# A change to a kernel

A Trainium2 kernel in raw Bass. Each change is traced through the code before it is run; then its result is given, and at the end why.

## The inputs

From the reference program:

~~~python
kernel_name = 'mk_gps_d1_gnn_r8_819f4f'
~~~

The reference program's inputs, by name, type and shape:

~~~text
x: float32 [6250, 256]
src: int32 [100000]
dst: int32 [100000]
L0_gnn_Wq: float32 [256, 256]
L0_gnn_Wk: float32 [256, 256]
L0_gnn_Wv: float32 [256, 256]
L0_gnn_Wo: float32 [256, 256]
L0_gnn_gamma: float32 [256]
L0_gnn_beta: float32 [256]
L0_mix_Wqkv: float32 [256, 768]
L0_mix_Wout: float32 [256, 256]
L0_mix_gamma: float32 [256]
L0_ffn_attention_mask: float32 [8, 1, 1, 512]
L0_ffn_wr: float32 [256, 1]
L0_ffn_br: float32 [1]
L0_ffn_w1: float32 [256, 1024]
L0_ffn_b1: float32 [1024]
L0_ffn_w2: float32 [1024, 256]
L0_ffn_b2: float32 [256]
~~~

## The kernel

This version passes the check below. Parts that the changes do not touch are left out, as marked.

~~~python
from contextlib import ExitStack
import numpy as np
import concourse.bass as bass
from concourse import mybir
F32 = mybir.dt.float32
BF16 = mybir.dt.bfloat16
I32 = mybir.dt.int32
ALU = mybir.AluOpType
ACT = mybir.ActivationFunctionType
AX = mybir.AxisListType.X
P = 128
N, D = 6250, 256
E = 100000
HEADS, DH = 8, 32
FF = 4 * D
NB = -(-N // P)
# ... lines 17 to 19 left out
GROUP = 16
QUADS = GROUP // 4
STEPS = -(-(TILES + NB - 1) // GROUP) * GROUP
TURNS = STEPS // GROUP
SROWS = -(-STEPS // P)
# ... lines 25 to 29 left out
HW = DH + 1
AW = HEADS * HW
KVW = D + AW
# ... lines 33 to 38 left out
class Tally:
    def __init__(self, eng, sem):
        self.eng, self.sem, self.base, self.n, self.turn, self.per = eng, sem, 0, 0, None, 0
# ... lines 42 to 44 left out
    def inc(self, ins):
        ins.then_inc(self.sem, 1)
# ... lines 47 to 49 left out
    def link(self, ins):
        self.inc(ins)
        self.wait()
# ... lines 53 to 72 left out
        self.real = not isinstance(i, int) or 0 <= self.b < NB
# ... lines 74 to 83 left out
def need(eng, sem, value):
    if not isinstance(value, int) or value > 0:
        eng.wait_ge(sem, value)
def step_values(nc, m, engine, table, at, n, top):
    return nc.values_load_multi_w_load_instructions(
        m.TAB[table:table + 1, ds(at, n)], engines=bass.OrderedEngineSet([engine]), min_val=0, max_val=top,
        skip_runtime_bounds_check_because="made from a sum of NB - 1 comparisons")[1]
def prepare_phase(nc, m, a):
    X = m.arena[:, 0:NB * D].rearrange("p (b c) -> p b c", b=NB)
    take = Carver(m.arena, NB * D)
    by_step = lambda v: v.rearrange("p (r e) -> p r e", r=SROWS)
    ENDI, ENDF = take(SROWS, I32), take(SROWS)
    BELOW = take(SROWS * NB).rearrange("p (r b) -> p r b", r=SROWS)
    CUT, BLK, START = take(NB), take(NB), take(NB)
    SID, BF, TF, OFF = (take(SROWS) for _ in range(4))
    THIRD = [take(SROWS) for _ in range(3)]
    TI = take(SROWS, I32)
    TABF = take(TABS * SROWS).rearrange("p (k r) -> p k r", k=TABS)
    TABI = take(P, I32)
    PADI = take(P, I32)
    PASSED = take(SROWS * NB).rearrange("p (r b) -> p r b", r=SROWS)
    DROW, SROW, KEY, MASK, MASK2 = (by_step(take(SROWS * P)) for _ in range(5))
    DINT, SINT = (by_step(take(SROWS * P, I32)) for _ in range(2))
    RELB = by_step(take(SROWS * P // 2, BF16))
    EN = by_step(take(SROWS * 3))
    G = by_step(take(SROWS * 3 * GROUP))
    REF = by_step(take(SROWS * 4))
    BEFORE = by_step(take(SROWS * 3))
    CARRY, RELC = BEFORE[:, :, 1], take(SROWS)
# ... lines 113 to 115 left out
    CT = by_step(take(SROWS * CW))
    BNST = take(6 * NB).rearrange("p (b k) -> p b k", b=NB)
    pair = lambda n: take(2 * n).rearrange("p (u c) -> p u c", u=2)
    XN = take(3 * D).rearrange("p (u c) -> p u c", u=3)
    three = lambda n: take(3 * n).rearrange("p (u c) -> p u c", u=3)
    MK, MV, KV = (pair(n) for n in (D, D, KVW))
    QM, XB = three(D), three(D)
    XT = pair(D).rearrange("p u (k t) -> p u k t", k=2)
    QR = take(2 * HEADS).rearrange("p (s h) -> p s h", s=2)
    TOP, TOPT = take(D), take(2)
    DIAG = take(D).rearrange("p (k c) -> p k c", k=2)
    assert take.at <= m.arena.shape[1]
    last1 = lambda v: v.rearrange("p (r o) -> p r o", o=1)
# ... lines 129 to 134 stand in the diff
        PX = ctx.enter_context(nc.psum_tensor("PX", [P, 2, 512], F32))
        PP = ctx.enter_context(nc.psum_tensor("PP", [P, 2, 6 * D], F32))
        wp_in, w_in, e_in, rows_in, end_set, end_in = (sem(n) for n in ("wp_in", "w_in", "e_in", "rows_in", "end_set", "end_in"))
# ... lines 138 to 143 left out
            "ends_known", "ends_out", "ends_back", "chunk_known", "chunk_out"))
        pad_made, x_zeroed, rows_placed = sem("pad_made"), sem("x_zeroed"), sem("rows_placed")
        xn_made, turned, xt_made, done = (sem(n) for n in ("p_xn", "p_turned", "p_xt", "p_done"))
# ... lines 147 to 153 stand in the diff
        block = ctx.enter_context(nc.Block())
        real = lambda b: 0 <= b < NB
        first_row = 9
        @block.sync
        def _(sp):
# ... lines 159 to 177 left out
            def tables(s):
                if s == 6:
                    sp.wait_ge(tab_made, 1)
                    sp.dma_start(m.tab_d[:, :], TABI[0:TABS * SROWS, :]).then_inc(tab_out, 16)
# ... lines 182 to 186 left out
                if 0 <= s - 12 < SROWS:
# ... lines 188 to 191 left out
                if 0 <= s - 14 < SROWS:
# ... lines 193 to 201 left out
                    sp.wait_ge(tab_out, 16)
                    sp.dma_start(m.TAB[:, :], m.tab_d[:, :].rearrange("(k r) p -> k (r p)", k=TABS)).then_inc(tab_out, 16)
# ... lines 204 to 210 stand in the diff
                    sp.wait_ge(xn_made, s + 1)
                    sp.dma_start(m.xn_d[s * P:(s + 1) * P, :], XN[:, s % 3, :]).then_inc(xn_out[s % 3], 16)
                b = s - 1
                if real(b):
                    u = b % 2
                    sp.wait_ge(kv_copied, b + 1)
# ... lines 217 to 233 stand in the diff
            for u in range(3):
                last = 16 * len(range(u, NB, 3))
                sp.wait_ge(xn_out[u], last)
                sp.wait_ge(xb_out[u], last)
                sp.wait_ge(qs_out[u], last)
# ... lines 239 to 245 stand in the diff
            pool.wait_ge(pad_made, 1)
            nc.gpsimd.memset(PADI[0:1, :], NB * P).then_inc(pad_made, 1)
            nc.gpsimd.iota(SID, pattern=[[P, SROWS]], base=0, channel_multiplier=1,
# ... lines 249 to 253 left out
            nc.gpsimd.memset(m.ident[:, :], 0.0).then_inc(made, 1)
            nc.gpsimd.memset(m.ones[:, :], 1.0).then_inc(made, 1)
# ... lines 256 to 264 left out
            nc.gpsimd.affine_select(out=m.ident[:, :], in_=m.ident[:, :], compare_op=ALU.not_equal, fill=1.0,
# ... lines 266 to 270 left out
            for r in range(SROWS):
                for k, (out, rows) in enumerate(((DINT, m.dst_rows), (SINT, m.src_rows))):
                    nc.gpsimd.indirect_dma_start(
                        out=out[:, r, :], out_offset=None, in_=rows[:, :],
                        in_offset=bass.IndirectOffsetOnAxis(ap=TI[:, r:r + 1], axis=0)).then_inc(rows_in, 16)
            pool.wait_ge(w_in, 16 * 9)
            for b in range(NB):
                if b % each == 0:
                    pool.wait_ge(x_in[b // each], 32 if b // each == PARTS - 1 else 16)
# ... lines 280 to 285 stand in the diff
            one = lambda v: v.rearrange("(o p) -> o p", o=1)
            act.dma_start(m.dst_rows[0:FULL, :], a.dst[0:cut].rearrange("(t p) -> t p", p=P)).then_inc(e_in, 16)
# ... lines 288 to 291 left out
            act.dma_start(one(m.dst_rows[FULL, ELAST:P]), PADI[0:1, 0:P - ELAST]).then_inc(e_in, 16)
            act.dma_start(one(m.src_rows[FULL, ELAST:P]), PADI[1:2, 0:P - ELAST]).then_inc(e_in, 16)
# ... lines 294 to 302 stand in the diff
            ):
                act.dma_start(out, src, allow_slow_non_contiguous=True).then_inc(wp_in, 16)
# ... lines 305 to 314 left out
            def root(g):
                act.wait_ge(spread_set, 1)
                act.wait_ge(stat_var, each * (g + 1))
# ... lines 318 to 351 stand in the diff
            pe.wait_ge(counted, 1)
            pe.wait_ge(made, 12)
# ... lines 354 to 359 stand in the diff
                    u = b % 2
                    if b == 0:
# ... lines 362 to 365 left out
                    need(pe, xt_made, b - 1)
                    if 2 <= b - first_row < SROWS + 2:
                        pe.wait_ge(rows_placed, b - first_row - 1)
                    for k in range(2):
                        ins = nc.tensor.transpose(PX[:, u, k * P:(k + 1) * P], XN[:, b % 3, k * P:(k + 1) * P], m.ident[:, :])
                    r = b - first_row
                    if 0 <= r < SROWS:
                        n = min(P, STEPS - r * P)
                        pe.wait_ge(rel_known, 1)
                        for k, rows in enumerate((DROW, SROW)):
                            ins = nc.tensor.transpose(PX[:, u, D + k * P:D + k * P + n], rows[0:n, r, :], m.ident[0:n, 0:n])
                    ins.then_inc(turned, 1)
                b = s - 1
                if real(b):
                    u = b % 2
# ... lines 381 to 401 stand in the diff
            wide = [P, SROWS, NB]
            nc.vector.memset(m.eps[:, :], EPS).then_inc(spread_set, 1)
            nc.vector.memset(ENDI, 4 * NB * P).then_inc(end_set, 1)
            nc.vector.memset(X[:, NB - 1, :], 0.0).then_inc(x_zeroed, 1)
            nc.vector.memset(KV[:, :, D:KVW].rearrange("p u (h w) -> p u h w", w=HW)[:, :, :, DH], 1.0).then_inc(ones_set, 1)
            t.inc(nc.vector.memset(TOP, -BIG))
# ... lines 408 to 412 left out
            nc.vector.tensor_reduce(CUT, BELOW.rearrange("p r b -> p b r"), AX, ALU.add).then_inc(counted, 1)
            dve.wait_ge(counted, 2)
            t.link(nc.vector.tensor_tensor(CUT, PX[:, 0, 0:NB], BLK, ALU.add))
            t.link(nc.vector.tensor_tensor(PASSED, last1(SID).broadcast_to(wide), block_row(CUT), ALU.is_ge))
            t.link(nc.vector.tensor_reduce(BF, PASSED[:, :, 1:NB], AX, ALU.add))
# ... lines 418 to 421 left out
            for k in range(3):
                t.inc(nc.vector.tensor_reduce(THIRD[k], PASSED[:, :, 3 - k:NB:3], AX, ALU.add))
# ... lines 424 to 426 left out
            t.inc(nc.vector.tensor_scalar(TABF[:, TAB_Q, :], BF, 1.0, float(AW), ALU.add, ALU.mult))
# ... lines 428 to 431 left out
            t.link(nc.vector.scalar_tensor_tensor(out=TABF[:, TAB_SHUT, :], in0=BF, scalar=4.0 * AW, in1=THIRD[2],
# ... lines 433 to 447 left out
            nc.vector.tensor_copy(TABI[0:TABS * SROWS, :], PX[0:TABS * SROWS, 1, 0:P]).then_inc(tab_made, 1)
            head = lambda x: x.rearrange("p (h d) -> p h d", h=HEADS)
            over = lambda x: x.rearrange("p (h o) -> p h o", o=1).broadcast_to([P, HEADS, DH])
# ... lines 451 to 460 left out
            def normal(b):
# ... lines 462 to 465 left out
                need(dve, turned, b - 2)
                nc.vector.tensor_scalar(XN[:, u, :], X[:, b, :], m.stat[:, b, 0:1], m.rstd[:, b:b + 1],
                                        ALU.subtract, ALU.mult).then_inc(xn_made, 1)
# ... lines 469 to 474 stand in the diff
                                               in1=over(QR[:, 1, :]), op0=ALU.mult, op1=ALU.mult).then_inc(q_made, 1)
            def tops(b):
                u = b % 2
# ... lines 478 to 487 stand in the diff
                nc.vector.tensor_tensor(TOP[0:n, :], TOP[0:n, :], MK[0:n, u, :], ALU.max).then_inc(maxed, 1)
            def place(r):
                u, n = (first_row + r) % 2, min(P, STEPS - r * P)
                dve.wait_ge(turned, first_row + r + 1)
                dve.wait_ge(xt_made, first_row + r + 1)
                t.inc(nc.vector.tensor_copy(m.REL[:, r * P:r * P + n], PX[:, u, D:D + n]))
                nc.vector.tensor_copy(m.SRC[:, r * P:r * P + n], PX[:, u, D + P:D + P + n]).then_inc(rows_placed, 1)
            def rows_known():
                dve.wait_ge(rows_in, 32 * SROWS)
                t.inc(nc.vector.tensor_copy(SROW, SINT))
                t.link(nc.vector.tensor_copy(KEY, DINT))
                t.link(nc.vector.tensor_tensor(DROW, KEY, last1(OFF).broadcast_to([P, SROWS, P]), ALU.add))
# ... lines 500 to 513 left out
            def neighbours():
                dve.wait_ge(ends_back, 32 * SROWS)
# ... lines 516 to 520 left out
                for k in range(4):
                    t.inc(nc.vector.tensor_tensor(
                        CT[:, :, EQ0 + k * 2 * GROUP:EQ0 + (k + 1) * 2 * GROUP].rearrange("p r (e x) -> p r e x", e=2), keys,
                        REF[:, :, k:k + 1].rearrange("p r (o e) -> p r o e", o=1).broadcast_to([P, SROWS, 2, GROUP]),
                        ALU.not_equal))
                t.inc(nc.vector.tensor_tensor(CT[:, :, EQC0:EQC0 + 4], REF, BEFORE[:, :, 1:2].broadcast_to([P, SROWS, 4]),
# ... lines 527 to 531 left out
            def pairs():
                t.link(nc.vector.tensor_tensor(CT[:, :, XA0:XA0 + P], m.iota_row[:, :].rearrange("p (o n) -> p o n", o=1)
                                               .broadcast_to([P, SROWS, P]), last1(RELC).broadcast_to([P, SROWS, P]), ALU.is_equal))
                nc.vector.tensor_scalar(CT[:, :, XA0:XA0 + P], CT[:, :, XA0:XA0 + P], SIGN, IS1, ALU.mult,
# ... lines 536 to 542 stand in the diff
                    spreads(s // 5 + 1)
                if s % 5 == 3 and s // 5 + 1 < PARTS:
                    invert(s // 5 + 1)
# ... lines 546 to 555 left out
                if 0 <= s - first_row - 1 < SROWS:
                    place(s - first_row - 1)
                if s == 23:
                    neighbours()
                if s == 24:
# ... lines 561 to 574 stand in the diff
    RING = m.arena[:, 0:SLOTS * KVW].rearrange("p (s c) -> p s c", s=SLOTS)
    take = Carver(m.arena, SLOTS * KVW)
    spare = Carver(m.WP.rearrange("p k n -> p (k n)"))
    OHT = take(2 * 8 * P).rearrange("p (h j e) -> p h j e", h=2, j=8)
    OH = take(2 * 8 * P).rearrange("p (h j n) -> p h j n", h=2, j=8)
    REL = take(8 * P, BF16).rearrange("p (h j e) -> p h j e", h=2, j=8)
    ZERO = take(AW // 2, BF16)
    RAW, YM, AWAY, AT = take(4), take(HEADS), take(1), take(8)
    assert take.at <= m.arena.shape[1]
    CT = spare(3 * XA0).rearrange("p (u w) -> p u w", u=3)
    XA = spare(P)
    MK, KX = spare(D), spare(D)
    MV = spare(2 * P + 2).rearrange("p (k w) -> p k w", k=2)
    SUM = spare(2 * P + 2).rearrange("p (k w) -> p k w", k=2)
    SC, TOP, EXI = spare(P), spare(P), spare(P + 1)
# ... lines 590 to 593 left out
    assert spare.at <= 12 * D
    late = Carver(m.arena)
    CTX, CTXT = (late(2 * P).rearrange("p (k c) -> p k c", k=2) for _ in range(2))
    SAME, RDEN = late(P), late(2)
    MIX = NB
    with ExitStack() as ctx:
        sem = lambda n: m.sem(n)
        PQ = ctx.enter_context(nc.psum_tensor("PQ", [P, 2, 2 * BANK], F32))
# ... lines 602 to 604 left out
        PS_EX, PS_CTX = PS_SC, PS[:, 168:168 + 2 * P + 2]
        rel_in = [sem(f"e_rel{h}") for h in range(2)]
        hot_t = [sem(f"e_hott{h}") for h in range(2)]
        kv_in = [sem(f"e_kv{k}") for k in range(3 * QUADS)]
# ... lines 609 to 652 left out
        def _(sp):
# ... lines 654 to 662 left out
            def load_key(i):
                sp.dma_start(MK, m.mk_d[ds(i * P, P), :]).then_inc(mk_in, 16)
            def load_value(i):
                sp.dma_start(MV[:, :, 0:P], m.mv_d[ds(i * P, P), :].rearrange("p (k c) -> p k c", k=2)).then_inc(mv_in, 16)
            def turn(i, k, u):
                if at_most(i, TURNS - 2):
# ... lines 669 to 673 left out
                if at_most(i, TURNS - 2):
                    sp.wait_ge(apart, i * 4 + 4)
                    load_rel(i + 1, 1)
                if at_least(i, 2) and at_most(i, TURNS - 2):
                    sp.wait_ge(subbed, i - 1)
                    load_chunk(i + 1, (u + 1) % 3)
                if at_least(i, 1) and at_most(i, TURNS - 1):
# ... lines 681 to 695 left out
        def _(pool):
            def turn(i, k, u):
                for q in range(QUADS):
# ... lines 699 to 701 left out
                    for j in range(4 * q, 4 * q + 4):
                        nc.gpsimd.indirect_dma_start(
# ... lines 704 to 710 stand in the diff
            for g in range(P // DH):
                pool.wait_ge(same, g + 1)
                nc.gpsimd.memset(SAME[g * DH:(g + 1) * DH, g * DH:(g + 1) * DH], 1.0).then_inc(same, 1)
        @block.scalar
        def _(act):
            def hots_t(i, q):
# ... lines 717 to 722 left out
                nc.scalar.activation(OHT[:, h, a:a + 4, :], OHT[:, h, a:a + 4, :], ACT.Relu, scale=-1.0,
                                     bias=m.ones[:, 0:1]).then_inc(hot_t[h], 1)
            def places(c):
                need(act, hot_b, c * 2)
                nc.scalar.activation(AT, m.REL[:, ds(c * GROUP + 8, 8)], ACT.Copy, scale=-1.0).then_inc(placed, 1)
# ... lines 728 to 733 left out
            def hots(c, q):
                act.wait_ge(spaced, c * 8 + (4 * q - 4))
                a = 4 * (q - 2)
                nc.scalar.activation(OH[:, 1, a:a + 4, :], OH[:, 1, a:a + 4, :], ACT.Relu, scale=-1.0,
                                     bias=m.ones[:, 0:1]).then_inc(hot_b, 1)
            def ends_of(c, q):
                return step_values(nc, m, mybir.EngineType.Activation, TAB_SHUT, c * GROUP + 4 * q, 4, NB * AW * 4)
            def close(c, s, w):
                need(act, stepped, c * GROUP + s)
                need(act, shut, c * GROUP + s)
                nc.scalar.activation(m.QA[:, ds(w // 4, AW)], PA[:, ds(bank(w % 4), AW)], ACT.Copy).then_inc(shut, 1)
            def weights(c):
                act.wait_ge(subbed, c + 1)
                nc.scalar.activation(EXI, EXI, ACT.Exp, scale=SCALE).then_inc(exped, 1)
            def key_weights(c):
                act.wait_ge(k_sub, c + 1)
                nc.scalar.activation(KX, KX, ACT.Exp).then_inc(k_exp, 1)
# ... lines 751 to 810 left out
            nc.scalar.activation(m.QA[:, NB * AW:(NB + 1) * AW], PA[:, (NB - 1) % 3 * BANK:(NB - 1) % 3 * BANK + AW],
                                 ACT.Copy).then_inc(shut, 1)
        @block.tensor
        def _(pe):
            def expand(i, q, j, start):
# ... lines 816 to 818 left out
                ins = nc.tensor.matmul(PQ[:, q % 2, j * D:(j + 1) * D], OHT[:, q // 2, 4 * (q % 2) + j, :],
                                       m.QA[:, ds(start, D)], start=True, stop=True)
                if j == 3:
                    ins.then_inc(q_out, 1)
# ... lines 823 to 861 left out
            def turn_scores(c):
# ... lines 863 to 866 left out
                nc.tensor.transpose(PS_SC, SC, m.ident[:, :]).then_inc(sc_turned, 1)
# ... lines 868 to 878 left out
            def context(i):
# ... lines 880 to 884 left out
                for k in range(2):
                    ins = nc.tensor.matmul(PS_CTX[:, k * (P + 1):(k + 1) * (P + 1)], KX[0:n, k * P:(k + 1) * P], MV[0:n, k, :],
                                           start=True, stop=True)
                ins.then_inc(ctx_out, 1)
# ... lines 889 to 913 left out
            for k in range(3):
                nc.tensor.matmul(PA[:, k * BANK:k * BANK + AW], ZERO[0:1, 0:P], ZERO[0:1, 0:AW], start=True, stop=False,
# ... lines 916 to 922 left out
            for k in range(2):
                ins = nc.tensor.transpose(PQ[:, 0, k * P:(k + 1) * P], CTX[:, k, :], m.ident[:, :])
            ins.then_inc(ctx_turned, 1)
            pe.wait_ge(ctxt_made, 1)
            for k in range(2):
                ins = nc.tensor.matmul(PQ[:, 1, k * D:(k + 1) * D], CTXT[:, k, :], m.Wout[:, k, :], start=True, stop=True)
            ins.then_inc(m_made, 1)
        @block.vector
        def _(dve):
            def hots(c):
                need(dve, stepped, c * GROUP - 8)
                nc.vector.tensor_tensor(OH[:, 0, :, :], m.iota_row[:, :].rearrange("p (o n) -> p o n", o=1).broadcast_to([P, 8, P]),
                                        m.REL[:, ds(c * GROUP, 8)].rearrange("p (j o) -> p j o", o=1).broadcast_to([P, 8, P]),
# ... lines 936 to 942 stand in the diff
                dve.wait_ge(mulled, i * 4 + (q + 1))
                if q == 0:
                    need(dve, sc_turned, i)
                nc.vector.tensor_reduce(SC.rearrange("p (h j) -> p j h", h=HEADS)[:, 4 * q:4 * q + 4, :],
                                        quad(u, q)[:, :, 0:D].rearrange("p j (h d) -> p j h d", d=DH), AX, ALU.add).then_inc(scored, 1)
            def weigh(c, u, q):
# ... lines 949 to 951 left out
                values = quad(u, q)[:, :, D:KVW].rearrange("p j (h w) -> p j h w", w=HW)
                nc.vector.tensor_tensor(values, values, PS_EX.rearrange("p (h j o) -> p j h o", h=HEADS, o=1)[:, 4 * q:4 * q + 4, :, :]
                                        .broadcast_to([P, 4, HEADS, HW]), ALU.mult).then_inc(v_mulled, 1)
            def context_key(i):
                dve.wait_ge(mk_in, i * 16 + 16)
                need(dve, ctx_out, i)
                nc.vector.tensor_tensor(KX, MK, m.TOPB[:, :], ALU.subtract).then_inc(k_sub, 1)
# ... lines 959 to 962 left out
            def local_top(t, c, k, u):
# ... lines 964 to 966 left out
                t.link(nc.vector.tensor_tensor_scan(TOP, cut[:, 0:P], PS_SC, -BIG, ALU.add, ALU.max))
                t.link(nc.vector.tensor_tensor_scan(TOP[:, ::-1], cut[:, 1:P + 1][:, ::-1], TOP[:, ::-1], -BIG, ALU.add, ALU.max))
                nc.vector.tensor_tensor(ENDS, m.diag[:, :].rearrange("p (o x) -> p o x", o=1).broadcast_to([P, 2, GROUP]),
                                        TOP[:, 0:P:P - 1].rearrange("p (e o) -> p e o", o=1).broadcast_to([P, 2, GROUP]),
                                        ALU.mult).then_inc(ends_made, 1)
            def whole_top(t, c, u):
# ... lines 973 to 977 left out
                t.link(nc.vector.tensor_reduce(RAW, SPREAD, AX, ALU.max))
                t.link(nc.vector.scalar_tensor_tensor(out=TOPS[:, u, :], in0=CT[:, u, EQC0:EQC0 + 4], scalar=carried, in1=RAW,
                                                      op0=ALU.add, op1=ALU.max))
                t.link(nc.vector.tensor_tensor_scan(TOP, cut[:, 0:P], TOP, TOPS[:, u, 0:1], ALU.add, ALU.max))
# ... lines 982 to 1062 left out
            dve.wait_ge(same, P // DH + 1)
# ... lines 1064 to 1070 left out
def output_phase(nc, m, a):
# ... lines 1072 to 1074 left out
    QI, NI, XB, BASE = (ring(4, D) for _ in range(4))
    AI, YG, YX = (ring(3, D) for _ in range(3))
    ATQ = ring(3, 2 * D)
# ... lines 1078 to 1081 left out
    WM, MEAN = take(2 * D).rearrange("p (k c) -> p k c", k=2), take(2)
    AHEAD = 3
    with ExitStack() as ctx:
        sem = lambda n: m.sem(n)
        four = lambda n: [m.sem(f"{n}{u}") for u in range(4)]
        PT = ctx.enter_context(nc.psum_tensor("POT", [P, 3, 512], F32))
        PO = ctx.enter_context(nc.psum_tensor("POO", [P, 4, 512], F32))
        q_in, n_in, xb_in, base_out = four("o_qin"), four("o_nin"), four("o_xbin"), four("o_baseout")
        shares, centred, at_made, turned, at_copied, o_made = (sem(n) for n in (
            "o_shares", "o_centred", "o_at", "o_turned", "o_copied", "o_made"))
        squared, rooted, inverted, scaled, summed, x1_made, spread = (sem(n) for n in (
# ... lines 1093 to 1099 left out
        def _(sp):
            def load(b):
                need(sp, turned, b - 3)
                sp.dma_start(QI[:, b % 4, :], m.qs_d[b * P:(b + 1) * P, :]).then_inc(q_in[b % 4], 16)
# ... lines 1104 to 1145 left out
        def _(act):
            def copy(b):
                act.wait_ge(turned, b + 1)
                need(act, o_made, b - 2)
                nc.scalar.activation(ATQ[:, b % 3, :], PT[:, b % 3, :], ACT.Copy).then_inc(at_copied, 1)
# ... lines 1151 to 1185 left out
        def _(pe):
            def turn(b):
# ... lines 1188 to 1192 left out
                for k in range(2):
                    ins = nc.tensor.transpose(PT[:, b % 3, k * P:(k + 1) * P], AI[:, b % 3, k * P:(k + 1) * P], m.ident[:, :])
                ins.then_inc(turned, 1)
            def mix(b):
# ... lines 1197 to 1205 left out
                for k in range(2):
                    ins = nc.tensor.matmul(PO[:, b % 4, D:2 * D], ATQ[:, b % 3, D + k * P:D + (k + 1) * P], WM[:, k, :],
                                           start=(k == 0), stop=(k == 1))
                ins.then_inc(o_made, 1)
# ... lines 1210 to 1215 left out
        def _(dve):
# ... lines 1217 to 1244 left out
            def stats(b):
                dve.wait_ge(x1_made, b + 1)
                t.link(nc.vector.bn_stats(BST[:, b % 2, :], X1(b)))
                nc.vector.bn_aggr(VAR[:, (b + AHEAD) % 6, 0:2], BST[:, b % 2, :]).then_inc(spread, 1)
# ... lines 1249 to 1272 left out
def feed_forward_phase(nc, m, a):
    KT = -(-KEEP // P)
# ... lines 1275 to 1278 left out
    WK = m.arena[:, 17000:29800]
    take, spot = Carver(m.arena), Carver(m.arena, 17000)
    HOT = take(NB * P).rearrange("p (b q) -> p b q", b=NB)
    LIST = take(NB * 2 * KT).rearrange("p (b k t) -> p b k t", b=NB, k=2)
    XG, BG, TMP, RES = (take(4 * D).rearrange("p (b c) -> p b c", b=4) for _ in range(4))
    W1 = spot(2 * FF).rearrange("p (k n) -> p k n", k=2)
    W2 = spot(2 * FF).rearrange("p (c n) -> p c n", c=8)
    HT = WK[:, 4096:4096 + 8 * 512].rearrange("p (c t) -> p c t", c=8)
    XT = WK[:, 4096 + 4096:4096 + 4096 + 1024].rearrange("p (k t) -> p k t", k=2)
    S = [WK[:, 4096 + 5120 + 64 * k:4096 + 5120 + 64 * k + NB] for k in range(9)]
# ... lines 1289 to 1296 left out
    with ExitStack() as ctx:
        sem = lambda n: m.sem(n)
        PH = ctx.enter_context(nc.psum_tensor("PFH", [P, 4, 512], F32))
        PY = ctx.enter_context(nc.psum_tensor("PFY", [P, 2, 512], F32))
        PX = ctx.enter_context(nc.psum_tensor("PFX", [P, 2, 512], F32))
        PS, PL = PX[:, 0, :], PX[:, 1, :]
# ... lines 1303 to 1306 left out
        h_made, h_act, y_made, y_taken, done, passed = (sem(n) for n in (
# ... lines 1308 to 1317 left out
        def _(pool):
            def gather(out, source, index, signal):
                nc.gpsimd.indirect_dma_start(out=out, out_offset=None, in_=source,
                                             in_offset=bass.IndirectOffsetOnAxis(ap=index, axis=0)).then_inc(signal, 16)
# ... lines 1322 to 1328 left out
            def gather_base(i, b, first):
                if b == 0:
                    pool.wait_ge(ib, i + 1)
                if not first:
                    pool.wait_ge(done, i * 4 + b - 3)
                pool.sem_inc(passed, 1)
                gather(BG[:, b, :], a.out[:, :], IB[:, b:b + 1], b_in[b])
            def scatter(i, b, n):
                if b == 0:
                    pool.wait_ge(iz, i + 1)
                pool.wait_ge(done, i * 4 + b + 1)
                pool.sem_inc(passed, 1)
                nc.gpsimd.indirect_dma_start(
                    out=a.out[:, :], out_offset=bass.IndirectOffsetOnAxis(ap=IS[0:n, b:b + 1], axis=0),
                    in_=RES[0:n, b, :], in_offset=None).then_inc(out_done[b], 16)
# ... lines 1344 to 1360 left out
        def _(act):
            def copy_x(i, n):
                act.wait_ge(x_turned, i + 1)
                for k in range(2):
                    nc.scalar.activation(XT[:, k, 0:n], PX[:, k, 0:n], ACT.Copy).then_inc(x_copied, 1)
# ... lines 1366 to 1382 left out
        def _(pe):
            with pe.Fori(0, 8) as r:
                pe.wait_ge(counted, r + 1)
                nc.tensor.matmul(PS[:, 0:DIGIT - 1], m.ones[:, :], COUNT, start=True, stop=True).then_inc(total, 1)
# ... lines 1387 to 1389 left out
            nc.tensor.matmul(PS[:, 192:192 + NB], m.ones[:, :], TIE, start=True, stop=True).then_inc(tied, 1)
            pe.wait_ge(kept, 1)
            nc.tensor.matmul(PS[:, 256:256 + NB], m.upper[:, :], SEL, start=True, stop=True)
            nc.tensor.matmul(PS[:, 320:320 + NB], m.ones[:, :], SEL, start=True, stop=True).then_inc(ranked, 1)
            for b in range(NB):
                if b % 7 == 0:
                    pe.wait_ge(hot, b // 7 + 1)
                ins = nc.tensor.matmul(PL[:, 0:2 * KT], HOT[:, b, :], LIST[:, b, :, :].rearrange("p k t -> p (k t)"),
                                       start=(b == 0), stop=(b == NB - 1))
            ins.then_inc(listed, 1)
            def turn(i, n):
                for b in range(n):
                    pe.wait_ge(x_in[b], (i + 1) * 16)
                    for k in range(2):
                        ins = nc.tensor.transpose(PX[:, k, b * P:(b + 1) * P], XG[:, b, k * P:(k + 1) * P], m.ident[:, :])
                ins.then_inc(x_turned, 1)
            def hidden(i, n, first):
                pe.wait_ge(x_copied, i * 2 + 2)
                for c in range(8):
                    if c >= 4 or not first:
                        pe.wait_ge(h_act, i * 8 + c - 3)
                    for k in range(2):
                        ins = nc.tensor.matmul(PH[:, c % 4, 0:n], W1[:, k, c * P:(c + 1) * P], XT[:, k, 0:n],
                                               start=(k == 0), stop=(k == 1))
                    ins.then_inc(h_made, 1)
            def out(i, n, first):
                pe.wait_ge(h_act, i * 8 + 8)
                for b in range(n):
                    if b >= 2 or not first:
                        pe.wait_ge(y_taken, i * 4 + b - 1)
                    for c in range(8):
                        ins = nc.tensor.matmul(PY[:, b % 2, 0:D], HT[:, c, b * P:(b + 1) * P], W2[:, c, :],
                                               start=(c == 0), stop=(c == 7))
                    ins.then_inc(y_made, 1)
# ... lines 1424 to 1439 left out
        def _(dve):
# ... lines 1441 to 1458 left out
            def search(key, base):
# ... lines 1460 to 1462 left out
                with dve.Fori(0, 4) as r:
# ... lines 1464 to 1468 left out
                    nc.vector.tensor_reduce(COUNT, CMP, AX, ALU.add).then_inc(counted, 1)
# ... lines 1470 to 1530 left out
            def finish(i, b, first):
                k = i * 4 + b
                dve.wait_ge(y_made, k + 1)
                if not first:
                    dve.wait_ge(done, k - 3)
# ... lines 1536 to 1540 left out
                nc.vector.scalar_tensor_tensor(out=RES[:, b, :], in0=TMP[:, b, :], scalar=FOUND[:, 1, ds(k, 1)],
                                               in1=BG[:, b, :], op0=ALU.mult, op1=ALU.add).then_inc(done, 1)
# ... lines 1543 to 1556 left out
def build_program(nc, a):
    m = Mem()
    with ExitStack() as ctx:
        sb = lambda n, shape, dt=F32: ctx.enter_context(nc.sbuf_tensor(n, shape, dt))
        m.QA = sb("block_rows", [P, (NB + 1) * AW])
        m.arena = sb("arena", [P, SLOTS * KVW + 5280])
        m.WP = sb("w_project", [P, 2, 6 * D])
        m.Wo, m.Wout, m.Wmix = sb("w_o", [P, 2, D]), sb("w_out", [P, 2, D]), sb("w_mix", [P, 2, D])
        m.rows = sb("row_vectors", [P, 5, D])
        m.REL, m.SRC = sb("relative", [P, STEPS]), sb("source", [P, STEPS], I32)
        m.TAB = sb("step_tables", [TABS, SALL], I32)
        m.ident, m.ones, m.upper = sb("ident", [P, P]), sb("ones", [P, P]), sb("upper", [P, P])
# ... lines 1569 to 1579 left out
        m.kv_d = dram("kv_rows", [NB * P, KVW])
        m.mk_d, m.mv_d, m.xn_d, m.xb_d, m.qs_d, m.xn2_d = (dram(n, [NB * P, D]) for n in (
            "mix_k_rows", "mix_v_rows", "xn_rows", "xb_rows", "mix_q_rows", "xn2_rows"))
        for phase in (prepare_phase, edge_phase, output_phase, feed_forward_phase):
            used = []
            m.sem = lambda name: used.append(nc.alloc_semaphore(name)) or used[-1]
# ... lines 1586 to 1604 left out
~~~

## The check

Each version is built for the chip and then run in the instruction-level simulator with its race detector on. The run must end, and the outputs must be finite and agree with the reference within bounds. A version can fail by a data race, a semaphore race, a deadlock, NaN or inf, wrong values, a read of memory that it has not written, or a refusal by the build. The simulator fills memory that was never written with NaN and refuses most reads of bytes that still belong to an earlier tile.

## Change 1, to the kernel above

~~~diff
--- before.py
+++ after.py
@@ -129,6 +129,11 @@
     FULL = TILES - 1
     PARTS = 7
     each = NB // PARTS
+    TAIL = NB - 7
+    XTT = m.arena[:, 33 * D:40 * D].rearrange("p (u k t) -> p u k t", u=7, k=2)
+    xt = lambda b: XT[:, b % 2, :, :] if b < TAIL else XTT[:, b - TAIL, :, :]
+    FIRST = m.arena[:, 0:GROUP * KVW].rearrange("p (s c) -> p s c", s=GROUP)
+    assert GROUP * KVW <= 33 * D
     with ExitStack() as ctx:
         sem = lambda n: m.sem(n)
         three_sems = lambda n: [m.sem(f"{n}{u}") for u in range(3)]
@@ -147,7 +152,8 @@
         mv_copied, kv_copied, mk_copied, maxed = (sem(n) for n in ("p_mv", "p_kv", "p_mk", "p_max"))
         q_sub, q_exp, q_made = (sem(n) for n in ("p_qsub", "p_qexp", "p_qmade"))
         xn_out = [sem(f"p_xno{u}") for u in range(3)]
-        kv_out, mix_out = ([m.sem(f"{n}{u}") for u in range(2)] for n in ("p_kvo", "p_mixo"))
+        kv_out, mk_out, mv_out = ([m.sem(f"{n}{u}") for u in range(2)] for n in ("p_kvo", "p_mko", "p_mvo"))
+        kv_made, mk_made, mv_made, first_in = (sem(n) for n in ("p_kvm", "p_mkm", "p_mvm", "p_first"))
         xb_out, qs_out = (three_sems(n) for n in ("p_xbo", "p_qso"))
         xb_made, ones_set = sem("p_xb"), sem("p_ones")
         top_turned, diag_made, spread = (sem(n) for n in ("p_topt", "p_diag", "p_spread"))
@@ -204,7 +210,16 @@
                 if s == 28:
                     sp.wait_ge(chunk_known, 1)
                     sp.dma_start(m.chunk_d[:, :].rearrange("(r p) w -> p r w", p=P), CT).then_inc(chunk_out, 16)
-            for s in range(NB + 4):
+            def store_value(b):
+                sp.wait_ge(mv_copied, b + 1)
+                sp.dma_start(m.mv_d[b * P:(b + 1) * P, :], MV[:, b % 2, :]).then_inc(mv_out[b % 2], 16)
+            def store_key(b):
+                sp.wait_ge(mk_copied, b + 1)
+                sp.dma_start(m.mk_d[b * P:(b + 1) * P, :], MK[:, b % 2, :]).then_inc(mk_out[b % 2], 16)
+            def store_query(b):
+                sp.wait_ge(q_made, b + 1)
+                sp.dma_start(m.qs_d[b * P:(b + 1) * P, :], QM[:, b % 3, :]).then_inc(qs_out[b % 3], 16)
+            for s in range(NB + 3):
                 if s % 4 == 1 and s // 4 + 2 < PARTS:
                     rows(s // 4 + 2)
                 if real(s):
@@ -217,17 +232,24 @@
                     if b == 0:
                         sp.wait_ge(ones_set, 1)
                     sp.dma_start(m.kv_d[b * P:(b + 1) * P, :], KV[:, u, :]).then_inc(kv_out[u], 16)
-                    sp.wait_ge(mk_copied, b + 1)
-                    sp.dma_start(m.mv_d[b * P:(b + 1) * P, :], MV[:, u, :]).then_inc(mix_out[u], 16)
-                    sp.dma_start(m.mk_d[b * P:(b + 1) * P, :], MK[:, u, :]).then_inc(mix_out[u], 16)
+                    if b < TAIL:
+                        store_value(b)
+                        store_key(b)
                 b = s - 3
                 if real(b):
                     u = b % 3
                     sp.wait_ge(xb_made, b + 1)
                     sp.dma_start(m.xb_d[b * P:(b + 1) * P, :], XB[:, u, :]).then_inc(xb_out[u], 16)
-                    sp.wait_ge(q_made, b + 1)
-                    sp.dma_start(m.qs_d[b * P:(b + 1) * P, :], QM[:, u, :]).then_inc(qs_out[u], 16)
+                    if b < TAIL:
+                        store_query(b)
                 tables(s)
+            for b in range(TAIL, NB):
+                store_key(b)
+            for b in range(TAIL, NB):
+                store_value(b)
+                if b > TAIL:
+                    store_query(b - 1)
+            store_query(NB - 1)
             sp.wait_ge(tab_out, 32)
             sp.wait_ge(rel_out, 16 * SROWS)
             sp.wait_ge(chunk_out, 16)
@@ -239,7 +261,8 @@
             for u in range(2):
                 last = 16 * len(range(u, NB, 2))
                 sp.wait_ge(kv_out[u], last)
-                sp.wait_ge(mix_out[u], 2 * last)
+                sp.wait_ge(mk_out[u], last)
+                sp.wait_ge(mv_out[u], last)
         @block.gpsimd
         def _(pool):
             nc.gpsimd.memset(PADI[0:2, :], 0).then_inc(pad_made, 1)
@@ -280,6 +303,15 @@
                 if b >= 3:
                     pool.wait_ge(xb_out[b % 3], b // 3 * 16)
                 nc.gpsimd.tensor_tensor(XB[:, b % 3, :], X[:, b, :], m.rows[:, 1, :], ALU.add).then_inc(xb_made, 1)
+            pool.wait_ge(xb_made, NB)
+            pool.wait_ge(rows_placed, SROWS)
+            for u in range(2):
+                pool.wait_ge(kv_out[u], 16 * len(range(u, NB, 2)))
+            for j in range(GROUP):
+                nc.gpsimd.indirect_dma_start(
+                    out=FIRST[:, j, :], out_offset=None, in_=m.kv_d[:, :],
+                    in_offset=bass.IndirectOffsetOnAxis(ap=m.SRC[:, j:j + 1], axis=0)).then_inc(first_in, 16)
+            pool.wait_ge(first_in, 16 * GROUP)
         @block.scalar
         def _(act):
             cut = FULL * P
@@ -294,9 +326,9 @@
             full = lambda v: v.rearrange("(o c) -> o c", o=1).broadcast_to([P, D])
             mix = a.L0_mix_Wqkv.rearrange("(k p) n -> p k n", p=P)
             for out, src in (
-                (m.WP[:, :, 0:256], a.L0_gnn_Wq.rearrange("(k p) n -> p k n", p=P)),
-                (m.WP[:, :, 256:512], a.L0_gnn_Wk.rearrange("(k p) n -> p k n", p=P)),
-                (m.WP[:, :, 512:768], a.L0_gnn_Wv.rearrange("(k p) n -> p k n", p=P)),
+                (m.WP[:, :, 0:256], a.L0_gnn_Wk.rearrange("(k p) n -> p k n", p=P)),
+                (m.WP[:, :, 256:512], a.L0_gnn_Wv.rearrange("(k p) n -> p k n", p=P)),
+                (m.WP[:, :, 512:768], a.L0_gnn_Wq.rearrange("(k p) n -> p k n", p=P)),
                 (m.WP[:, :, 768:1024], mix[:, :, D:2 * D]),
                 (m.WP[:, :, 1024:1280], mix[:, :, 2 * D:3 * D]),
                 (m.WP[:, :, 1280:1536], mix[:, :, 0:D]),
@@ -318,34 +350,59 @@
                 nc.scalar.activation(m.rstd[:, g * each:(g + 1) * each], m.stat[:, g * each:(g + 1) * each, 1], ACT.Sqrt,
                                      bias=m.eps[:, :]).then_inc(stat_std, 1)
             root(0)
-            for s in range(NB + 3):
-                b = s
-                if real(b):
-                    u = b % 2
-                    act.wait_ge(turned, b + 1)
+            def turned_copy(b):
+                act.wait_ge(turned, b + 1)
+                if b < TAIL + 2:
                     need(act, done, b - 1)
-                    nc.scalar.activation(XT[:, u, :, :], PX[:, u, 0:D].rearrange("p (k t) -> p k t", k=2), ACT.Copy).then_inc(xt_made, 1)
+                if b == TAIL:
+                    act.wait_ge(xb_made, 40)
+                nc.scalar.activation(xt(b), PX[:, b % 2, 0:D].rearrange("p (k t) -> p k t", k=2), ACT.Copy).then_inc(xt_made, 1)
+            def copy_kv(b):
+                u = b % 2
+                act.wait_ge(kv_made, b + 1)
+                if b >= 2:
+                    act.wait_ge(kv_out[u], b // 2 * 16)
+                nc.scalar.activation(KV[:, u, 0:D], PP[:, u, 0:D], ACT.Copy)
+                nc.scalar.activation(KV[:, u, D:KVW].rearrange("p (h w) -> p h w", w=HW)[:, :, 0:DH],
+                                     PP[:, u, D:2 * D].rearrange("p (h d) -> p h d", d=DH), ACT.Copy).then_inc(kv_copied, 1)
+            def copy_mk(b):
+                u = b % 2
+                act.wait_ge(mk_made, b + 1)
+                nc.scalar.activation(m.QA[:, b * AW + AW:b * AW + AW + D], PP[:, u, 2 * D:3 * D], ACT.Copy)
+                need(act, maxed, b - 1)
+                if b >= 2:
+                    act.wait_ge(mk_out[u], b // 2 * 16)
+                nc.scalar.activation(MK[:, u, :], PP[:, u, 3 * D:4 * D], ACT.Copy).then_inc(mk_copied, 1)
+            def copy_mv(b):
+                u = b % 2
+                act.wait_ge(done, b + 1)
+                if b >= 2:
+                    act.wait_ge(mv_out[u], b // 2 * 16)
+                nc.scalar.activation(MV[:, u, :], PP[:, u, 4 * D:5 * D], ACT.Copy).then_inc(mv_copied, 1)
+            def exps(b):
+                act.wait_ge(q_sub, b + 1)
+                nc.scalar.activation(QM[:, b % 3, :], QM[:, b % 3, :], ACT.Exp).then_inc(q_exp, 1)
+            for s in range(NB + 1):
+                if real(s):
+                    turned_copy(s)
                 b = s - 1
-                if real(b):
-                    u = b % 2
-                    act.wait_ge(done, b + 1)
-                    if b >= 2:
-                        act.wait_ge(mix_out[u], b // 2 * 32)
-                    nc.scalar.activation(MV[:, u, :], PP[:, u, 4 * D:5 * D], ACT.Copy).then_inc(mv_copied, 1)
-                    nc.scalar.activation(m.QA[:, b * AW + AW:b * AW + AW + D], PP[:, u, 0:D], ACT.Copy)
-                    if b >= 2:
-                        act.wait_ge(kv_out[u], b // 2 * 16)
-                    nc.scalar.activation(KV[:, u, 0:D], PP[:, u, D:2 * D], ACT.Copy)
-                    nc.scalar.activation(KV[:, u, D:KVW].rearrange("p (h w) -> p h w", w=HW)[:, :, 0:DH],
-                                         PP[:, u, 2 * D:3 * D].rearrange("p (h d) -> p h d", d=DH), ACT.Copy).then_inc(kv_copied, 1)
-                    need(act, maxed, b - 1)
-                    nc.scalar.activation(MK[:, u, :], PP[:, u, 3 * D:4 * D], ACT.Copy).then_inc(mk_copied, 1)
+                if 0 <= b < TAIL:
+                    copy_mv(b)
+                    copy_kv(b)
+                    copy_mk(b)
+                elif real(b):
+                    copy_kv(b)
                 if s % 5 == 2 and s // 5 + 1 < PARTS:
                     root(s // 5 + 1)
-                b = s - 2
-                if real(b):
-                    act.wait_ge(q_sub, b + 1)
-                    nc.scalar.activation(QM[:, b % 3, :], QM[:, b % 3, :], ACT.Exp).then_inc(q_exp, 1)
+                if 0 <= s - 2 < TAIL:
+                    exps(s - 2)
+            for b in range(TAIL, NB):
+                copy_mk(b)
+            for b in range(TAIL, NB):
+                copy_mv(b)
+                if b > TAIL:
+                    exps(b - 1)
+            exps(NB - 1)
             act.wait_ge(w_in, 16 * 9)
         @block.tensor
         def _(pe):
@@ -354,6 +411,14 @@
             nc.tensor.matmul(PX[:, 0, 0:NB], m.ones[:, :], CUT, start=True, stop=True).then_inc(counted, 1)
             pe.wait_ge(tab_known, 1)
             nc.tensor.transpose(PX[0:TABS * SROWS, 1, 0:P], TABF.rearrange("p k r -> p (k r)"), m.ident[:, :]).then_inc(tab_turned, 1)
+            def products(b, g, made_here, taken):
+                need(pe, taken, b - 1)
+                if g == 2:
+                    need(pe, mv_copied, b - 1)
+                for k in range(2):
+                    ins = nc.tensor.matmul(PP[:, b % 2, g * 512:(g + 1) * 512], xt(b)[:, k, :],
+                                           m.WP[:, k, g * 512:(g + 1) * 512], start=(k == 0), stop=(k == 1))
+                ins.then_inc(made_here, 1)
             for s in range(NB + 1):
                 b = s
                 if real(b):
@@ -381,21 +446,24 @@
                     if b == 0:
                         pe.wait_ge(wp_in, 16 * 6)
                     pe.wait_ge(xt_made, b + 1)
-                    need(pe, mk_copied, b - 1)
-                    need(pe, q_sub, b - 1)
-                    for g in range(3):
-                        for k in range(2):
-                            ins = nc.tensor.matmul(PP[:, u, g * 512:(g + 1) * 512], XT[:, u, k, :],
-                                                   m.WP[:, k, g * 512:(g + 1) * 512], start=(k == 0), stop=(k == 1))
-                    ins.then_inc(done, 1)
-            pe.wait_ge(maxed, NB)
-            for k in range(2):
-                ins = nc.tensor.transpose(PX[:, 0, k * P:(k + 1) * P], TOP[:, k * P:(k + 1) * P], m.ident[:, :])
-            ins.then_inc(top_turned, 1)
-            pe.wait_ge(diag_made, 2)
-            for k in range(2):
-                ins = nc.tensor.matmul(PX[:, 1, k * P:(k + 1) * P], m.ones[:, :], DIAG[:, k, :], start=True, stop=True)
-            ins.then_inc(spread, 1)
+                    products(b, 0, kv_made, kv_copied)
+                    if b < TAIL:
+                        products(b, 1, mk_made, mk_copied)
+                        products(b, 2, done, q_sub)
+            for b in range(TAIL, NB):
+                products(b, 1, mk_made, mk_copied)
+            for b in range(TAIL, NB):
+                products(b, 2, done, q_sub)
+                if b == TAIL + 2:
+                    pe.wait_ge(maxed, NB)
+                    for k in range(2):
+                        ins = nc.tensor.transpose(PX[:, 0, k * P:(k + 1) * P], TOP[:, k * P:(k + 1) * P], m.ident[:, :])
+                    ins.then_inc(top_turned, 1)
+                if b == TAIL + 4:
+                    pe.wait_ge(diag_made, 2)
+                    for k in range(2):
+                        ins = nc.tensor.matmul(PX[:, 1, k * P:(k + 1) * P], m.ones[:, :], DIAG[:, k, :], start=True, stop=True)
+                    ins.then_inc(spread, 1)
         @block.vector
         def _(dve):
             t = Tally(dve, chain)
@@ -469,6 +537,7 @@
             def query(b):
                 u = b % 3
                 dve.wait_ge(q_exp, b + 1)
+                need(dve, q_made, b)
                 t.link(nc.vector.tensor_reduce(QR[:, 1, :], head(QM[:, u, :]), AX, ALU.add))
                 t.link(nc.vector.reciprocal(QR[:, 1, :], QR[:, 1, :]))
                 nc.vector.scalar_tensor_tensor(out=head(QM[:, u, :]), in0=head(QM[:, u, :]), scalar=SCALE,
@@ -478,10 +547,13 @@
                 q = head(PP[:, u, 5 * D:6 * D])
                 dve.wait_ge(done, b + 1)
                 dve.wait_ge(mv_copied, b + 1)
+                need(dve, q_sub, b)
                 t.link(nc.vector.tensor_reduce(QR[:, 0, :], q, AX, ALU.max))
                 if b >= 3:
                     dve.wait_ge(qs_out[b % 3], b // 3 * 16)
                 nc.vector.tensor_tensor(head(QM[:, b % 3, :]), q, over(QR[:, 0, :]), ALU.subtract).then_inc(q_sub, 1)
+            def key_tops(b):
+                u = b % 2
                 dve.wait_ge(mk_copied, b + 1)
                 need(dve, maxed, b)
                 n = NLAST if b == NB - 1 else P
@@ -536,7 +608,7 @@
                                         ALU.add).then_inc(chunk_known, 1)
             spreads(0)
             invert(0)
-            for s in range(NB + 3):
+            for s in range(NB + 2):
                 if real(s):
                     normal(s)
                 if s % 5 == 1 and s // 5 + 1 < PARTS:
@@ -561,14 +633,23 @@
                     penalties()
                 if s == 25:
                     pairs()
-                if real(s - 3):
+                if 0 <= s - 3 < TAIL:
                     query(s - 3)
-                if real(s - 2):
+                if 0 <= s - 2 < TAIL:
                     tops(s - 2)
-            dve.wait_ge(top_turned, 1)
-            t.link(nc.vector.tensor_reduce(TOPT, PX[:, 0, 0:D].rearrange("p (k t) -> p k t", k=2), AX, ALU.max))
-            for k in range(2):
-                nc.vector.tensor_scalar(DIAG[:, k, :], m.ident[:, :], TOPT[:, k:k + 1], None, ALU.mult).then_inc(diag_made, 1)
+                    key_tops(s - 2)
+            for b in range(TAIL, NB):
+                key_tops(b)
+            for b in range(TAIL, NB):
+                tops(b)
+                if b == TAIL + 3:
+                    dve.wait_ge(top_turned, 1)
+                    t.link(nc.vector.tensor_reduce(TOPT, PX[:, 0, 0:D].rearrange("p (k t) -> p k t", k=2), AX, ALU.max))
+                    for k in range(2):
+                        nc.vector.tensor_scalar(DIAG[:, k, :], m.ident[:, :], TOPT[:, k:k + 1], None, ALU.mult).then_inc(diag_made, 1)
+                if b > TAIL:
+                    query(b - 1)
+            query(NB - 1)
             dve.wait_ge(spread, 1)
             t.link(nc.vector.tensor_copy(m.TOPB[:, :], PX[:, 1, 0:D]))
 def edge_phase(nc, m, a):
@@ -704,7 +785,7 @@
                             out=RING[:, u * GROUP + j, :], out_offset=None, in_=m.kv_d[:, :],
                             in_offset=bass.IndirectOffsetOnAxis(ap=m.SRC[:, i * GROUP + j:i * GROUP + j + 1], axis=0)
                         ).then_inc(kv_in[u * QUADS + q], 16)
-            for i in range(TURNS):
+            for i in range(1, TURNS):
                 turn(i, i // 3, i % 3)
             pool.wait_ge(stepped, STEPS)
             nc.gpsimd.memset(SAME, 0.0).then_inc(same, 1)
@@ -936,7 +1017,7 @@
                                         ALU.is_equal).then_inc(hot, 1)
             def multiply(i, k, u, q):
                 dve.wait_ge(q_out, i * 4 + (q + 1))
-                dve.wait_ge(kv_in[u * QUADS + q], k * 64 + 64)
+                need(dve, kv_in[u * QUADS + q], k * 64 + (64 if u else 0))
                 keys = quad(u, q)[:, :, 0:D]
                 nc.vector.tensor_tensor(keys, PQ[:, q % 2, :].rearrange("p (j c) -> p j c", j=4), keys, ALU.mult).then_inc(mulled, 1)
             def add_up(i, u, q):
~~~

### Trace

**Step 1: the hunks in order.**
- Constants: TAIL, the `XTT` alias (arena 33·D to 40·D), `xt(b)`, and `FIRST` (arena 0 to GROUP·KVW).
- Semaphores: `mix_out` is split into `mk_out` and `mv_out`; `kv_made`, `mk_made`, `mv_made`, `first_in` are new.
- SP: three store helpers, loop NB+3, then a tail of key, value and query stores; the end waits are split.
- Pool: waits, then 16 gathers into `FIRST`.
- WP column order becomes Wk, Wv, Wq.
- ACT: copies split by PSUM bank, with deferred tails.
- PE: `products` per bank g, with tails; the TOP transpose and spread move inside.
- DVE: `tops`/`key_tops` split, two extra waits, tails.
- Edge phase: Pool starts at turn 1; the `kv_in` threshold drops by 64 when u is 0.

**Step 2: sizes.** NB = 49, `each` = 7, TAIL = 42, AW = 8·33 = 264, KVW = 520. `XTT` is elements 8448..10240, seven blocks of 256, which are X blocks 33..39. `FIRST` is 0..8320, X blocks 0..32 (half of 32). 8320 ≤ 8448, so the two are disjoint and the assert holds. `xt(b)` gives [P,2,128] in both branches.

**Step 3: columns.** After the WP reorder, PP holds K 0:D, V D:2D, Q 2D:3D, mixK 3D:4D, mixV 4D:5D, mixQ 5D:6D. `copy_kv` reads 0:D and D:2D, `copy_mk` sends 2D:3D to QA and 3D:4D to MK, `copy_mv` reads 4D:5D, `tops` reads 5D:6D. All match. The last QA write ends at 48·264+264+256 = 13192, within 13200.

**Step 4: PSUM banks.** PP per u is 1536 floats, three 2 KiB banks, and each g is one bank. Can PE write a bank while ACT or DVE reads it? For g=0, `need(pe, kv_copied, b - 1)` covers both ACT reads, since the Trainium skill's PSUM page says the ScalarE queue is strict FIFO and the increment is on the second copy. g=1 waits on `mk_copied`, which follows the QA copy. g=2 has two readers and waits on both `q_sub` and `mv_copied`. ACT against DVE in bank 2: `dve.wait_ge(mv_copied, b + 1)` separates them. Each group has start on k=0 and stays alone in its bank.

**Step 5: does the XTT write hit live X data?** At b=42 ACT waits `turned` ≥ 43, so DVE has issued the normalisation of blocks 0..42 and PE has consumed it; that covers DVE reads of 33..39. Pool also reads X for XB: `act.wait_ge(xb_made, 40)` means blocks 0..39 are read. Pool blocks 40..48 start at 10240, beyond XTT. Statistics for the last group are at s=26. Covered.

**Step 6: can that wait on 40 hang?** Pool block 39 needs `xb_out[0]` ≥ 208, thirteen stores, the last being block 36, stored by SP at s=39. That SP step needs copies of block 38, made by ACT at s=39, and query stores only up to 35 before it. No dependency reaches ACT s=42.

**Step 7: XT reuse.** `turned_copy(b)` for b<44 needs `done` ≥ b-1, so block b-2's last product has been read. From 44 on each XTT block is private and is never overwritten, so dropping the wait costs nothing. For b=43 it needs done 42, i.e. `products(41, 2)`, issued at PE s=42 and needing q_sub 40 and mv_copied 40, both earlier. PX reuse still has `need(pe, xt_made, b - 1)`.

**Step 8: middle trip, s=20.** PE runs products(19): needs kv, mk, mv copies and q_sub at 18. DVE tops(17) runs at its step 19 and needs copies from ACT step 18. ACT step 20 `copy_mk(19)` needs maxed 18 from `key_tops(17)`, DVE step 19, and `mk_out[1]` ≥ 144: stores 1,3,..17 are nine, 9·16 = 144. SP put store 17 at s=18. No cycle.

**Step 9: loop ends.** SP runs s to 51, so xb store 48 happens. ACT runs s to 49, with copy_kv(48) last and exps(41) at s=43. DVE runs to 50; query(41) is at s=44, where SP also stores it. Blocks 42..48 of key, value and query appear once in each tail.

**Step 10: key tail.** copy_mk(42) needs `mk_out[0]` ≥ 336: even blocks 0..40 are 21 stores, exact. copy_mk(44) needs 352, store_key(42) in SP's tail, plus maxed 43 from key_tops(42). PE products(44,1) needs mk_copied 43. Every engine proceeds in block order.

**Step 11: value tail.** copy_mv(46) needs store_value(44), which SP issues after store_query(42). That needs q_made 43, and DVE runs query(42) after tops(43), with exps(42) issued after copy_mv(43). Closed. tops(45) needs `qs_out[0]` ≥ 240, fifteen stores including 42: issued. copy_mv(48) needs store 46, which follows store_query(44), and query(44) comes after tops(45). tops(48) needs 256, store_query(45), behind store_value(46); query(45) needs exps(45), after copy_mv(46). No cycle.

**Step 12: moved TOP work.** PE at b=44 waits maxed 49, reached before DVE enters its second tail. DVE at b=45 needs done 46 for tops(45), then `top_turned`. PE then passes products(46,2), which needs only q_sub 45 and mv_copied 45, and waits `diag_made` 2, set by DVE. PX banks 0 and 1 were last read by ACT under xt_made 49, waited for by products(48,0), and place's reads were waited for by b=17. The matmul waits for DIAG; the final read waits for `spread`.

**Step 13: DVE scratch.** QR halves are guarded by `need(dve, q_sub, b)` and `need(dve, q_made, b)` before being rewritten. QM slots wait on `qs_out`. MK and TOP order on `maxed`.

**Step 14: the early gather.** It overwrites X blocks 0..32. `rows_placed` ≥ 7 (STEPS 832, SROWS 7) alone only reaches DVE step 16, so what orders normal(32)? The waits on all `kv_out` do: every stored block passed kv_copied, kv_made, xt_made, turned, xn_made. Pool's own reads finish by `pool.wait_ge(xb_made, NB)`. The source kv_d is complete at the full counts: `kv_out` is 25·16 and 24·16. SRC columns 0..15 are written by place(0). `first_in` is 256 on one semaphore, waited for only at the full total, so mixed completions do no harm. Indirect DMA from GpSimd is the legal route.

**Step 15: edge phase.** RING slots 0..15 equal FIRST. Turn 0 skips its wait; turn 3 (u=0, k=1) needs 64, and only one round of four gathers has incremented it by then. u=1 with k=0 needs 64 from turn 1. Counts match. No printed edge line writes the ring before turn 0. Unprinted lines of `turn` and any other `kv_in` waiter cannot be checked. The unused `mv_made` is harmless; six more semaphores net are added to a total that is not printed.

**Step 16: weighing.** No fault appears on the printed lines. The riskiest access is the gather into live X, closed by Pool's waits on `xb_made` NB and on both full `kv_out` counts; the XTT write is closed by `xb_made` 40. The forecast is that it passes.

Verdict before the run: it passes the check (chance of passing: 86 in 100).

### Result

The version passed the check.

## Why change 1 passed

A near version failed with a data race:

~~~text
RaceCondition: Single-core race (core 0)
WRITE(arena) without proper synchronization with prior op READ(arena) which is DVE instruction #527, but this WRITE is only synchronized with DVE instructions through #526.
[cut]
~~~

From that version to this one:

~~~diff
--- before.py
+++ after.py
@@ -538,4 +538,5 @@
                 u = b % 3
                 dve.wait_ge(q_exp, b + 1)
+                need(dve, q_made, b)
                 t.link(nc.vector.tensor_reduce(QR[:, 1, :], head(QM[:, u, :]), AX, ALU.add))
                 t.link(nc.vector.reciprocal(QR[:, 1, :], QR[:, 1, :]))
~~~

The easy place to break is the end of the deferred vector tail. The last trip, b = 48, runs `tops(48)` and then `query(b - 1)`. The next line is `query(NB - 1)`, so `query(47)` and `query(48)` stand back to back. Both use `QR[:, 1, :]`. The closing `scalar_tensor_tensor` of `query(47)` reads it through `over(QR[:, 1, :])` and increments only `q_made`. The opening `tensor_reduce` of `query(48)` overwrites it. The wait on `q_exp` does not order them, because `exps(48)` depends on `tops(48)`, which precedes `query(47)`.

`need(dve, q_made, b)` becomes a wait for 48 there, which is the completion of that reader. The near version lacks only this line. Its message reports an arena write against a vector read #527, synchronized only through #526. Likely #527 is that `scalar_tensor_tensor` and #526 the linked `reciprocal` before it; the message does not name the pair.

In the earlier kernel `tops(s - 2)` followed `query(s - 3)` on every trip that ran both, so `tops(48)` stood between `query(47)` and `query(48)`. Its linked reduce waited on a later vector completion, so two queries were never adjacent.

The deciding rule comes from the message: program order on the vector engine does not count as synchronization for this overwrite. The Trainium skill's VectorE page measures same-engine read-after-write, not this write-after-read, so harm on a chip is not shown.

The trace in hindsight. The forecast was right. Step 13 decided it, by naming `need(dve, q_made, b)` as the guard on the `QR` half. It did not locate the adjacent pair `query(47)`, `query(48)` where that guard is indispensable, and the last step ranked the early gather as riskier. Step 15 left open the unprinted lines of the edge phase's `turn`, any other `kv_in` waiter and the semaphore total; the pass settles these for the build and the simulator only.

To carry over. When per-block helpers on one engine are moved into a tail loop, look for two calls of one helper that become adjacent, and check that a wait covers the last reader of their shared scratch now that the helper between them, whose linked wait used to cover it, is gone.
